# A change to a kernel

A Trainium2 kernel in raw Bass. Each change is traced through the code before it is run; then its result is given, and at the end why.

## The inputs

The reference program's inputs, by name, type and shape:

~~~text
x: float32 [6250, 256]
src: int32 [200000]
dst: int32 [200000]
edge_attr_96: float32 [200000, 96]
L0_gnn_u: float32 [8, 64]
L0_gnn_W1: float32 [608, 1024]
L0_gnn_b1: float32 [1024]
L0_gnn_W2: float32 [1024, 256]
L0_gnn_b2: float32 [256]
L0_mix_W_qkv: float32 [256, 768]
L0_mix_b_qkv: float32 [768]
L0_mix_W_out: float32 [256, 256]
L0_mix_b_out: float32 [256]
L0_ffn_attention_mask: float32 [8, 1, 1, 512]
L0_ffn_wr: float32 [256, 1]
L0_ffn_br: float32 [1]
L0_ffn_w1: float32 [256, 1024]
L0_ffn_b1: float32 [1024]
L0_ffn_w2: float32 [1024, 256]
L0_ffn_b2: float32 [256]
~~~

## The kernel

This version passes the check below. Parts that the changes do not touch are left out, as marked.

~~~python
import numpy as np
import concourse.bass as bass
from concourse import mybir
from concourse.alu_op_type import AluOpType as ALU
from contextlib import ExitStack
ACT = mybir.ActivationFunctionType
f32 = mybir.dt.float32
i32 = mybir.dt.int32
f32r = mybir.dt.float32r
FMAX = float(np.finfo(np.float32).max)
P = 128
NODES, NF = 6250, 256
EDGES, EF = 200000, 96
HID = 1024
GF = 64
TILES = -(-NODES // P)
GT = 4
GROUPS = TILES // GT
LAST = NODES - (TILES - 1) * P
SIDE = 448
EPAD = SIDE * SIDE
R = EPAD // P
Q = R // 4
# ... lines 24 to 30 stand in the diff
SLAST = SEL - (STILES - 1) * P
TAIL = 3 * EF - 2 * P
AW = 2 * P + 3 * TAIL
AGG = 2 * EF
BL = 5
EPS = 1e-5
KF = NF // P
KH = HID // P
# ... lines 39 to 43 left out
    return nc.tensor.matmul(out, ll, rh, start=False, stop=stop)
def build(nc, x, dstp, edges, u, W1, b1, W2, b2, Wqkv, bqkv, Wout, bout, wr, br, w1, fb1, w2, fb2, out):
# ... lines 46 to 53 stand in the diff
    keep = ExitStack()
    with keep:
        ksb = lambda n, s, d=f32: keep.enter_context(nc.sbuf_tensor(n, s, d))
        ident = ksb("ident", [P, P])
        ones = ksb("ones", [P, P])
        shift = ksb("shift", [P, P])
        corner = ksb("corner", [P, P])
# ... lines 61 to 72 stand in the diff
        fsum = ksb("fsum", [P, TILES])
        ridx = ksb("ridx", [P, TILES])
        s_out = keep.enter_context(nc.semaphore("d_out"))
        with ExitStack() as ctx:
            sb = lambda n, s, d=f32: ctx.enter_context(nc.sbuf_tensor(n, s, d))
            ps = lambda n, s: ctx.enter_context(nc.psum_tensor(n, s, f32))
# ... lines 79 to 90 stand in the diff
            q2s = sb("q2s", [P, TILES])
            q4s = sb("q4s", [P, TILES])
            rq = sb("rq", [P, TILES])
            M = sb("M", [P, KF, NF])
# ... lines 95 to 131 left out
            a1, a2, a3 = (sb(f"a{i}", [P, TILES]) for i in range(3))
# ... lines 133 to 137 left out
            s_dst = sem("s_dst")
            s_load = [sem(f"s_load{i}") for i in range(XB)]
# ... lines 140 to 148 stand in the diff
            s_v = sem("s_v")
            s_stat = sem("s_stat")
# ... lines 151 to 170 left out
            s_fr = [sem(f"s_fr{i}") for i in range(2 * BL)]
            s_fs = sem("s_fs")
# ... lines 173 to 182 left out
            s_ba = sem("s_ba")
            s_bs = sem("s_bs")
# ... lines 185 to 199 stand in the diff
            qT1 = dprv[:, 0:KF * GT * P].bitcast(f32).rearrange("p (c n) -> p c n", c=KF)
            sq = (qT, qT1, xT, kc[:, 0:KF, :])
            stage = (bs, k2, xn[0], xn[1])
            def shape(g):
                return (1, LAST) if isinstance(g, int) and g == GROUPS else (GT, P)
# ... lines 205 to 209 left out
            def _(sp):
                sp.dma_start(dcur[:, :], dcur_v).then_inc(s_dst, 16)
                sp.dma_start(dprv[:, :], dprv_v).then_inc(s_dst, 16)
                for b in range(XB):
                    if b == 2:
                        sp.wait_ge(s_stat, 4 * GT)
                    sp.dma_start(xb[b][:, :, :, :].rearrange("p q i f -> p (q i) f"),
                                 ev[:, b * T:(b + 1) * T, :]).then_inc(s_load[b], 16)
                def dump_and_load(c, b, load):
                    sp.wait_ge(s_sum, c * TQ + TQ + 1)
                    sp.wait_ge(s_max, c * TQ + TQ + 1)
                    sp.dma_start(scan_v[:, quads(c), :], ob[b % OB][:, :, :]).then_inc(s_dump[b % OB], 16)
# ... lines 222 to 232 stand in the diff
            def _(pool):
                nc.gpsimd.memset(ident[:, :], 0.0).then_inc(s_id, 1)
# ... lines 235 to 241 left out
                for m, b in ((shift, 1), (corner, 1 - P)):
# ... lines 243 to 259 stand in the diff
                    pool.wait_ge(s_col, n)
                    pool.sem_inc(s_turn, 1)
# ... lines 262 to 287 stand in the diff
                def step(ins, wait=True):
                    nv[0] += 1
                    ins.then_inc(s_v, 1)
                    if wait:
                        dve.wait_ge(s_v, nv[0])
# ... lines 293 to 305 stand in the diff
                step(nc.vector.tensor_copy(node[:, :], nodei[:, :]))
# ... lines 307 to 309 left out
                dve.sem_inc(s_cbc, 1)
                def centre_weights():
# ... lines 312 to 321 left out
                    for c in range(KF):
                        for h in range(2):
                            w_ = Wqk[:, c, h * NF:(h + 1) * NF]
                            step(nc.vector.tensor_scalar(w_, w_, wm[:, 2 * c + h:2 * c + h + 1], None, ALU.subtract), False)
                    for h in range(2):
                        w_ = bqk[0:1, h * NF:(h + 1) * NF]
# ... lines 328 to 354 left out
                def deviations():
# ... lines 356 to 362 left out
                    dve.sem_inc(s_ln, 1)
                def rows_of_last_edges():
# ... lines 365 to 369 left out
                    dve.sem_inc(s_ridx, 1)
                def bias_row():
                    dve.wait_ge(s_wv, 2)
                    step(nc.vector.tensor_copy(brow[0][0:1, :], psR[0:1, 0:NF]))
# ... lines 374 to 391 stand in the diff
                    dve.wait_ge(s_tree, c * 4 + 4)
                    for q in range(TQ):
# ... lines 394 to 400 stand in the diff
                def key_norm(g, nt, rows):
# ... lines 402 to 428 left out
                with dve.Fori(1, 4) as h:
                    eight(h)
                for c in range(32, CHUNKS):
                    edge_chunk(c, c % XB, c // XB)
# ... lines 433 to 439 stand in the diff
                        dve.wait_ge(s_at, 4)
                        step(nc.vector.tensor_scalar(a1[:, :], q2s[:, :], 1e-7, None, ALU.add))
                        step(nc.vector.reciprocal(a2[:, :], a1[:, :]))
                        step(nc.vector.tensor_tensor(a3[:, :], sd[:, :], a2[:, :], ALU.mult))
# ... lines 444 to 446 left out
                        dve.sem_inc(s_fac, 1)
                dve.wait_ge(s_max, CHUNKS * TQ + 1)
                dve.wait_ge(s_sum, CHUNKS * TQ + 1)
                step(nc.vector.tensor_copy(ends[:, :], ob[0][:, TQ - 1, :]))
                dve.wait_ge(s_fs, TILES)
# ... lines 452 to 454 left out
            def _(act):
                act.dma_start(crow[0:1, :], rows_v[1:SIDE + 1, SIDE - 1:SIDE].rearrange("a b -> b a"), allow_slow_non_contiguous=True).then_inc(s_crow, 16)
# ... lines 457 to 529 left out
                def squares(g, t):
# ... lines 531 to 536 left out
                    col = bass.ds(k, 1)
# ... lines 538 to 638 left out
            def _(pe):
# ... lines 640 to 670 left out
                def queries_and_keys(g, t):
# ... lines 672 to 679 left out
                    for c in range(KF):
                        ins = nc.tensor.matmul(o, xT[:, c, t * P:t * P + rows], Wqk[:, c, :], start=False, stop=(c == KF - 1))
# ... lines 682 to 693 left out
                def key_products(g, e, t):
# ... lines 695 to 697 left out
                    s_, e_ = isinstance(g, int) and g == 0 and t == 0, isinstance(g, int) and g == GROUPS
# ... lines 699 to 701 left out
                def turn(g, e):
# ... lines 703 to 710 left out
                    for t in range(GT):
# ... lines 712 to 723 left out
                        for c in range(KF):
                            ins = nc.tensor.transpose(psT[(nt + t) % 2][:, c * P:c * P + rows], q2[0:rows, t, c * P:(c + 1) * P],
# ... lines 726 to 740 left out
                for c in range(KF):
                    ins = nc.tensor.matmul(psC[:, 510 + c:511 + c], krow[0:1, NF + c * P:NF + (c + 1) * P], ones[0:1, 0:1],
                                           start=True, stop=True)
                ins.then_inc(s_pt, 1)
                for d in range(KF):
# ... lines 746 to 748 left out
                    ins = nc.tensor.matmul(o, bqk[0:1, 2 * NF + d * P:2 * NF + (d + 1) * P], krow[0:1, 0:NF], start=False, stop=True)
                ins.then_inc(s_pt, 1)
                pe.wait_ge(s_at, 5)
                for c in range(KF):
                    for d in range(KF):
                        ins = nc.tensor.matmul(psQ[0][:, c * NF:(c + 1) * NF], WvT[:, d, c * P:(c + 1) * P], Wo[:, d, :],
# ... lines 755 to 757 left out
                def attention(g, e, n):
                    nt, rows = shape(g)
                    pe.wait_ge(s_ap[e], n)
                    for t in range(nt):
# ... lines 762 to 764 left out
                        for c in range(KF):
                            ins = nc.tensor.matmul(psT[t % 2][0:rows, 0:NF], sq[e][:, c, t * P:t * P + rows], M[:, c, :],
                                                   start=(c == 0), stop=(c == KF - 1))
                        ins.then_inc(s_qm, 1)
# ... lines 769 to 774 left out
        ctx2 = ExitStack()
        wsb = lambda n, s: [ctx2.enter_context(nc.sbuf_tensor(n + h, s, f32r)) for h in ("_hi", "_lo")]
        W1f = wsb("W1f", [P, 4, HID])
# ... lines 778 to 794 stand in the diff
            ps = lambda n, s: ctx.enter_context(nc.psum_tensor(n, s, f32))
            sem = lambda n: ctx.enter_context(nc.semaphore(n))
            rW1f = sb("rW1f", [P, 4, HID])
            rW1t = sb("rW1t", [3 * TAIL + 2, HID])
# ... lines 799 to 807 left out
            cT = sb("cT", [EF, 4, P])
# ... lines 809 to 816 stand in the diff
            psB = [ps(f"psB{i}", [P, 512]) for i in range(3)]
            s_v = sem("p_v")
# ... lines 819 to 823 left out
            s_cro = sem("p_cro")
# ... lines 825 to 833 left out
            def _(sp):
# ... lines 835 to 838 left out
                for i in range(3):
# ... lines 840 to 846 stand in the diff
                sp.wait_ge(s_cro, 16)
                sp.wait_ge(s_b1o, 32)
            @block.scalar
            def _(act):
                act.dma_start(W1u[:, :], W1[NF + 3 * EF:NF + 3 * EF + GF, :]).then_inc(s_wu, 16)
# ... lines 852 to 861 left out
                nc.scalar.copy(W1t[0:3 * TAIL, :], rW1t[0:3 * TAIL, :]).then_inc(s_hi, 1)
# ... lines 863 to 874 left out
            def _(pe):
# ... lines 876 to 886 left out
                for h in range(2):
                    ins = nc.tensor.transpose(psD[:, h * P:h * P + EF], cs[:, h, :], ident[0:EF, 0:EF])
                ins.then_inc(s_t, 1)
            @block.vector
            def _(dve):
                nv = [0]
                def step(ins, wait=True):
                    nv[0] += 1
                    ins.then_inc(s_v, 1)
                    if wait:
                        dve.wait_ge(s_v, nv[0])
                nc.vector.tensor_scalar(diag[:, :], ident[:, :], keepc[:, 0:1], None, ALU.mult).then_inc(s_diag, 1)
# ... lines 899 to 901 left out
                step(nc.vector.tensor_copy(cT[:, 3, :], psC[0:EF, P:2 * P]))
                step(nc.vector.tensor_scalar(cT[:, 1, :], cT[:, 0, :], 0.5, 2.0, ALU.subtract, ALU.mult))
                step(nc.vector.tensor_scalar(cT[:, 1, :], cT[:, 1, :], FMAX, None, ALU.mult))
                nc.vector.tensor_tensor_scan(cs[:, 0, :], cT[:, 1, :], cT[:, 2, :], -FMAX, ALU.min, ALU.max).then_inc(s_scan, 1)
# ... lines 906 to 948 stand in the diff
                for i in range(2):
# ... lines 950 to 954 left out
                nc.vector.tensor_tensor(b1l[0:1, :], b1s[0:1, :], b1h[0:1, :].bitcast(f32), ALU.subtract).then_inc(s_b1s, 1)
# ... lines 956 to 964 left out
        with ExitStack() as ctx:
            sb = lambda n, s, d=f32: ctx.enter_context(nc.sbuf_tensor(n, s, d))
            ps = lambda n, s: ctx.enter_context(nc.psum_tensor(n, s, f32))
            sem = lambda n: ctx.enter_context(nc.semaphore(n))
            pair = lambda n, s: [sb(n + h, s, f32r) for h in ("_hi", "_lo")]
            xTr = [sb(f"xTr{i}", [P, KF, GT * P]) for i in range(2)]
            xTs = pair("xTs", [P, KF, GT * P])
# ... lines 972 to 977 stand in the diff
            x2 = sb("x2", [P, GT, NF])
# ... lines 979 to 998 left out
            s_am = sem("b_am")
            s_turn = sem("b_turn")
            s_as = sem("b_as")
# ... lines 1002 to 1015 left out
            s_y = sem("b_y")
# ... lines 1017 to 1023 stand in the diff
            block = ctx.enter_context(nc.Block())
            @block.sync
            def _(sp):
                def load(g, e):
                    nt, rows = shape(g)
                    n = nt * rows
                    sp.dma_start(xTr[e][:, :, 0:n], xT_d[bass.ds(g, 1), :, :, 0:n].rearrange("o p c n -> p (o c) n")).then_inc(s_ld[e], 16)
                    sp.dma_start(bg[e][0:rows, 0:nt, :],
                                 base_d[bass.ds(g * GT * P, n), :].rearrange("(t p) f -> p t f", p=rows)).then_inc(s_lb[e], 16)
                    sp.dma_start(tg[e][0:rows, 0:nt, :],
                                 att_d[bass.ds(g * GT * P, n), :].rearrange("(t p) f -> p t f", p=rows)).then_inc(s_lb[e], 16)
# ... lines 1035 to 1060 left out
            @block.gpsimd
            def _(pool):
# ... lines 1063 to 1070 stand in the diff
                    gather_rows(e, nt, rows)
                def add_attention(g, e, n):
# ... lines 1073 to 1086 left out
                gather(GROUPS, 0)
# ... lines 1088 to 1121 stand in the diff
                    cols, r = slice(t * P, t * P + rows), slice(2 * TAIL, 3 * TAIL)
                    nc.vector.tensor_tensor(aggT[1][:, :, cols],
                                            psA[t % 2][:, 0:2 * P].rearrange("p (c n) -> p c n", c=2)[:, :, 0:rows],
                                            aggT[0][:, :, cols].bitcast(f32), ALU.subtract).then_inc(s_al, 1)
                    nc.vector.tensor_tensor(tailT[r, cols], psA[t % 2][r, 2 * P:2 * P + rows], tailT[r, cols].bitcast(f32),
                                            ALU.subtract).then_inc(s_al, 1)
                def nodes_low(g, e):
# ... lines 1129 to 1131 left out
                    nc.vector.tensor_tensor(xTs[1][:, :, n], xTr[e][:, :, n], xTs[0][:, :, n].bitcast(f32), ALU.subtract).then_inc(s_xl, 1)
                def relu_low(g, m):
# ... lines 1134 to 1136 left out
                    nc.vector.scalar_tensor_tensor(hT[1][:, m, n], psH[m % 4][:, n], 0.0, hT[0][:, m, n].bitcast(f32),
                                                   ALU.max, ALU.subtract).then_inc(s_rl, 1)
# ... lines 1139 to 1175 left out
                def finish(g, t):
# ... lines 1177 to 1183 left out
                    nc.vector.tensor_scalar(yr[r, t, 2 * NF:YROW], wst[r, t:t + 1].broadcast_to([rows, YROW - 2 * NF]), wrb[r, NF:NF + 1],
                                            None, ALU.add).then_inc(s_fin, 1)
                    if t == nt - 1:
# ... lines 1187 to 1196 stand in the diff
                def turn(g, e, h):
# ... lines 1198 to 1204 stand in the diff
                        if m >= GT and (not isinstance(g, int) or g >= 1):
                            finish(g - 1, m - GT)
                    after = shape(g + 1)[0] if nxt else 0
# ... lines 1208 to 1283 left out
            def _(pe):
                pe.wait_ge(s_one, 1)
# ... lines 1286 to 1293 stand in the diff
                            f = min(P, AW - i * P)
                            ins = nc.tensor.transpose(psA[t % 2][0:f, i * P:i * P + rows], agg[0:rows, t, i * P:i * P + f],
                                                      ident[0:rows, 0:rows])
                        ins.then_inc(s_A, 1)
                def hidden(g):
# ... lines 1299 to 1301 left out
                    for m in range(KH):
                        if not isinstance(g, int) or g * KH + m >= 4:
                            pe.wait_ge(s_rl, g * KH + m - 3)
                        o, w_ = psH[m % 4][:, n], slice(m * P, (m + 1) * P)
# ... lines 1306 to 1311 left out
                        ins = nc.tensor.matmul(o, W1t[:, w_], tailT[:, n], start=False, stop=True)
                        ins.then_inc(s_h, 1)
                def output(g, t):
# ... lines 1315 to 1317 left out
                    o, cols = psO[t % 2][0:rows, 0:NF], slice(t * P, t * P + rows)
                    for m in range(KH):
                        if t == 0:
                            pe.wait_ge(s_rl, g * KH + m + 1)
                        ins = split3(nc, o, [h_[:, m, cols] for h_ in hT], [w[:, m, :] for w in W2s], m == 0, m == KH - 1)
# ... lines 1323 to 1346 left out
        yg = [ctx3.enter_context(nc.sbuf_tensor(f"yg{i}", [P, GT, YROW], f32)) for i in range(2)]
# ... lines 1348 to 1395 left out
            first = sb("first", [P, STILES])
# ... lines 1397 to 1457 left out
                def step(ins):
                    nv[0] += 1
                    ins.then_inc(s_v, 1)
                    dve.wait_ge(s_v, nv[0])
# ... lines 1462 to 1590 left out
            def shape(g):
                return (1, SLAST) if g == SGROUPS else (GT, P)
# ... lines 1593 to 1731 left out
~~~

## The check

Each version is built for the chip and then run in the instruction-level simulator with its race detector on. The run must end, and the outputs must be finite and agree with the reference within bounds. A version can fail by a data race, a semaphore race, a deadlock, NaN or inf, wrong values, a read of memory that it has not written, or a refusal by the build. The simulator fills memory that was never written with NaN and refuses most reads of bytes that still belong to an earlier tile.

## Change 1, to the kernel above

~~~diff
--- before.py
+++ after.py
@@ -24,7 +24,7 @@
 T = 32
 TQ = T // 4
 CHUNKS = R // T
-XB, MB, OB = 4, 2, 2
+XB, OB = 4, 2
 SEL = NODES // 2 - 1
 STILES = -(-SEL // P)
 SGROUPS = STILES // GT
@@ -46,8 +46,8 @@
     dram = lambda n, s, d=f32: nc.dram_tensor(n, s, d).ap()
     xT_d = dram("xT_d", (GROUPS + 1, P, KF, GT * P))
     qT_d = dram("qT_d", (GROUPS + 1, P, KF, GT * P))
-    scan_d = dram("scan_d", (P * Q, AGG))
-    carry_d = dram("carry_d", (P, AGG))
+    scan_d = dram("scan_d", (P * Q + 1, AGG))
+    carry_d = dram("carry_d", (P + 1, AGG))
     base_d = dram("base_d", (NODES, NF))
     att_d = dram("att_d", (NODES, NF))
     yrow_d = dram("yrow_d", (NODES, YROW))
@@ -61,12 +61,13 @@
         node = ksb("node", [P, TILES])
         Eend = ksb("Eend", [P, TILES])
         Sbeg = ksb("Sbeg", [P, TILES])
-        idx = ksb("idx", [P, 3, TILES], i32)
-        iRaw, iScan, iCarry = (idx[:, i, :] for i in range(3))
+        idx = ksb("idx", [P, 4, TILES], i32)
+        iHead, iTail, iScan, iCarry = (idx[:, i, :] for i in range(4))
         has = ksb("has", [P, TILES])
         rcnt = ksb("rcnt", [P, TILES])
-        kSel = ksb("kSel", [P, 5, TILES])
-        mSel = ksb("mSel", [P, 5, TILES])
+        kSel = ksb("kSel", [P, TILES, 6])
+        mSel = ksb("mSel", [P, TILES, 6])
+        neutral = ksb("neutral", [1, AGG])
         wgt = ksb("wgt", [P, TILES])
         keepc = ksb("keepc", [P, 1])
         ends = ksb("ends", [P, AGG])
@@ -79,12 +80,10 @@
             sem = lambda n: ctx.enter_context(nc.semaphore(n))
             dcur = sb("dcur", [P, R], i32)
             dprv = sb("dprv", [P, R], i32)
-            kTri = sb("kTri", [P, Q, 3])
-            pTri = sb("pTri", [P, Q, 3])
             kQ = sb("kQ", [P, Q])
             mQ = sb("mQ", [P, Q])
             xb = [sb(f"xb{i}", [P, TQ, 4, EF]) for i in range(XB)]
-            mx = [sb(f"mx{i}", [P, TQ, 3, EF]) for i in range(MB)]
+            mxs = [sb(f"mx{i}", [P, TQ, 2, EF]) for i in range(2)]
             ob = [sb(f"ob{i}", [P, TQ, AGG]) for i in range(OB)]
             xg = [sb(f"xg{i}", [P, GT, NF]) for i in range(2)]
             xn = [sb(f"xn{i}", [P, GT, NF]) for i in range(2)]
@@ -140,9 +139,8 @@
             s_dump = [sem(f"s_dump{i}") for i in range(OB)]
             s_const = sem("s_const")
             s_wload = sem("s_wload")
-            s_masks = sem("s_masks")
-            s_pen = sem("s_pen")
-            s_mul = sem("s_mul")
+            s_neutral = sem("s_neutral")
+            s_neutral_out = sem("s_neutral_out")
             s_tree = sem("s_tree")
             s_max = sem("s_max")
             s_sum = sem("s_sum")
@@ -185,15 +183,14 @@
             s_bo = sem("s_bo")
             s_fac = sem("s_fac")
             s_act = sem("s_act")
-            s_pairs = sem("s_pairs")
             s_pc0 = sem("s_pc0")
             s_id = sem("s_id")
             s_xs = [sem(f"s_xs{i}") for i in range(4)]
             ev = edges.rearrange("(p r) f -> p r f", r=R)
             dcur_v = dstp[SIDE:SIDE + EPAD].rearrange("(p r) -> p r", r=R)
-            dprv_v = dstp[SIDE - 1:SIDE - 1 + EPAD].rearrange("(p r) -> p r", r=R)
+            dprv_v = dstp[SIDE - 4:SIDE - 4 + EPAD].rearrange("(p r) -> p r", r=R)
             rows_v = dstp.rearrange("(a b) -> a b", b=SIDE)
-            scan_v = scan_d.rearrange("(p q) f -> p q f", q=Q)
+            scan_v = scan_d[0:P * Q, :].rearrange("(p q) f -> p q f", q=Q)
             def quads(c):
                 return bass.ds(c * TQ, TQ)
             bs = dcur[:, 0:GT * NF].bitcast(f32).rearrange("p (t f) -> p t f", t=GT)
@@ -222,11 +219,15 @@
                     if load:
                         sp.dma_start(xb[b][:, :, :, :].rearrange("p q i f -> p (q i) f"),
                                      ev[:, bass.ds(c * T + XB * T, T), :]).then_inc(s_load[b], 16)
+                sp.wait_ge(s_neutral, 2)
+                sp.dma_start(scan_d[P * Q:P * Q + 1, :], neutral[0:1, :]).then_inc(s_neutral_out, 16)
+                sp.dma_start(carry_d[P:P + 1, :], neutral[0:1, :]).then_inc(s_neutral_out, 16)
                 with sp.Fori(0, 11) as g:
                     for b in range(XB):
                         dump_and_load(g * XB + b, b, True)
                 for c in range(44, CHUNKS):
                     dump_and_load(c, c % XB, c + XB < CHUNKS)
+                sp.wait_ge(s_neutral_out, 32)
                 sp.wait_ge(s_dump[0], 16 * 25)
                 sp.wait_ge(s_dump[1], 16 * 24)
             @block.gpsimd
@@ -243,17 +244,6 @@
                     nc.gpsimd.affine_select(out=m[:, :], in_=m[:, :], compare_op=ALU.not_equal, fill=1.0, base=b,
                                             pattern=[[-1, P]], channel_multiplier=1).then_inc(s_id, 1)
                 nc.gpsimd.iota(nodei[:, :], pattern=[[P, TILES]], base=0, channel_multiplier=1).then_inc(s_const, 1)
-                pool.wait_ge(s_masks, 1)
-                def mask(c, b, g):
-                    pool.wait_ge(s_load[b], g * 16 + 16)
-                    if not isinstance(c, int) or c >= MB:
-                        pool.wait_ge(s_max, c * TQ - TQ * MB + TQ + 1)
-                    x3 = xb[b][:, :, 0:3, :]
-                    k = kTri[:, quads(c), :].rearrange("p q (i o) -> p q i o", o=1).broadcast_to([P, TQ, 3, EF])
-                    p_ = pTri[:, quads(c), :].rearrange("p q (i o) -> p q i o", o=1).broadcast_to([P, TQ, 3, EF])
-                    nc.gpsimd.tensor_tensor(mx[b % MB][:, :, :, :], x3, p_, ALU.add).then_inc(s_pen, 1)
-                    pool.wait_ge(s_pen, c + 1)
-                    nc.gpsimd.tensor_tensor(x3, x3, k, ALU.mult).then_inc(s_mul, 1)
                 def columns(j, e):
                     nc.gpsimd.tensor_copy(rcol[e][:, :], ridxi[:, bass.ds(j * BL, BL)]).then_inc(s_col, 1)
                 def rows(b, n):
@@ -262,26 +252,17 @@
                     nc.gpsimd.indirect_dma_start(
                         out=fr[b][:, :], out_offset=None, in_=rows_v,
                         in_offset=bass.IndirectOffsetOnAxis(ap=rcol[b // BL][:, b % BL:b % BL + 1], axis=0)).then_inc(s_fr[b], 16)
-                for g in range(2):
-                    for b in range(XB):
-                        mask(g * XB + b, b, g)
                 pool.wait_ge(s_ridx, 1)
-                for g in range(2, 4):
-                    columns(g - 2, g % 2)
+                for j in range(2):
+                    columns(j, j)
                     for b in range(BL):
-                        if b < XB:
-                            mask(g * XB + b, b, g)
-                        rows((g % 2) * BL + b, g - 1)
-                with pool.Fori(2, 6) as h:
+                        rows(j * BL + b, j + 1)
+                with pool.Fori(1, 5) as h:
                     for e in range(2):
+                        pool.wait_ge(s_fs, h * (2 * BL) + e * BL - BL)
+                        columns(h * 2 + e, e)
                         for b in range(BL):
-                            if b < XB:
-                                mask(h * (2 * XB) + e * XB + b, b, h * 2 + e)
-                            if b == 0:
-                                pool.wait_ge(s_fs, h * (2 * BL) + e * BL - 3 * BL)
-                                columns(h * 2 + e - 2, e)
-                            rows(e * BL + b, h * 2 + e - 1)
-                mask(CHUNKS - 1, 0, 12)
+                            rows(e * BL + b, h * 2 + e + 1)
             @block.vector
             def _(dve):
                 nv = [0]
@@ -293,13 +274,12 @@
                 dve.wait_ge(s_dst, 32)
                 cq = dcur[:, :].rearrange("p (q i) -> p q i", i=4)
                 pq = dprv[:, :].rearrange("p (q i) -> p q i", i=4)
-                step(nc.vector.tensor_tensor(kTri[:, :, :], cq[:, :, 0:3], cq[:, :, 3:4].broadcast_to([P, Q, 3]), ALU.is_equal), False)
-                step(nc.vector.tensor_tensor(kQ[:, :], pq[:, :, 0], cq[:, :, 3], ALU.is_equal))
-                step(nc.vector.tensor_scalar(pTri[:, :, :], kTri[:, :, :], 1.0, FMAX, ALU.subtract, ALU.mult), False)
+                step(nc.vector.tensor_tensor(kQ[:, :], pq[:, :, 0], cq[:, :, 3], ALU.is_equal), False)
+                step(nc.vector.tensor_tensor(keepc[:, :], dprv[:, 0:1], dcur[:, R - 1:R], ALU.is_equal))
                 step(nc.vector.tensor_scalar(mQ[:, :], kQ[:, :], 0.5, 2.0, ALU.subtract, ALU.mult))
                 step(nc.vector.tensor_scalar(mQ[:, :], mQ[:, :], FMAX, None, ALU.mult))
-                step(nc.vector.tensor_tensor(keepc[:, :], dprv[:, 0:1], dcur[:, R - 1:R], ALU.is_equal))
-                dve.sem_inc(s_masks, 1)
+                nc.vector.memset(neutral[0:1, 0:EF], -FMAX).then_inc(s_neutral, 1)
+                nc.vector.memset(neutral[0:1, EF:AGG], 0.0).then_inc(s_neutral, 1)
                 nc.vector.memset(ob[1][:, TQ - 1, 0:EF], -FMAX).then_inc(s_max, 1)
                 nc.vector.memset(ob[1][:, TQ - 1, EF:AGG], 0.0).then_inc(s_sum, 1)
                 dve.wait_ge(s_const, 3)
@@ -374,18 +354,14 @@
                     step(nc.vector.tensor_tensor(brow[1][0:1, :], psR[0:1, 0:NF], brow[0][0:1, :].bitcast(f32), ALU.subtract))
                     dve.sem_inc(s_bw, 1)
                 def edge_chunk(c, b, g):
-                    X, m, o, oprev = xb[b], mx[b % MB], ob[b % OB], ob[(b + 1) % OB]
-                    dve.wait_ge(s_mul, c + 1)
-                    dve.wait_ge(s_pen, c + 1)
-                    nc.vector.tensor_tensor(m[:, :, 0, :], m[:, :, 0, :], m[:, :, 1, :], ALU.max).then_inc(s_tree, 1)
-                    nc.vector.tensor_tensor(m[:, :, 2, :], m[:, :, 2, :], X[:, :, 3, :], ALU.max).then_inc(s_tree, 1)
+                    X, mx, o, oprev = xb[b], mxs[b % 2], ob[b % OB], ob[(b + 1) % OB]
                     xp = X[:, :, :, :].rearrange("p q (h two) f -> p q h two f", two=2)
-                    for h in range(2):
-                        ins = nc.vector.tensor_tensor(X[:, :, 2 * h, :], X[:, :, 2 * h, :], X[:, :, 2 * h + 1, :], ALU.add)
-                        ins.then_inc(s_pairs, 1)
+                    dve.wait_ge(s_load[b], g * 16 + 16)
+                    nc.vector.tensor_tensor(mx[:, :, :, :], xp[:, :, :, 0, :], xp[:, :, :, 1, :], ALU.max).then_inc(s_tree, 1)
+                    dve.wait_ge(s_tree, c * 4 + 1)
+                    nc.vector.tensor_tensor(xp[:, :, :, 0, :], xp[:, :, :, 0, :], xp[:, :, :, 1, :], ALU.add).then_inc(s_tree, 1)
+                    nc.vector.tensor_tensor(mx[:, :, 0, :], mx[:, :, 0, :], mx[:, :, 1, :], ALU.max).then_inc(s_tree, 1)
                     dve.wait_ge(s_tree, c * 4 + 2)
-                    nc.vector.tensor_tensor(m[:, :, 0, :], m[:, :, 0, :], m[:, :, 2, :], ALU.max).then_inc(s_tree, 1)
-                    dve.wait_ge(s_pairs, c * 2 + 2)
                     nc.vector.tensor_tensor(X[:, :, 0, :], X[:, :, 0, :], X[:, :, 2, :], ALU.add).then_inc(s_tree, 1)
                     if not isinstance(c, int) or c >= OB:
                         dve.wait_ge(s_dump[b % OB], g * 32 + (b // OB) * 16)
@@ -394,7 +370,7 @@
                         prev = oprev[:, TQ - 1, :] if q == 0 else o[:, q - 1, :]
                         dve.wait_ge(s_max, c * TQ + q + 1)
                         nc.vector.scalar_tensor_tensor(o[:, q, 0:EF], prev[:, 0:EF], mQ[:, bass.ds(c * TQ + q, 1)],
-                                                       m[:, q, 0, :], ALU.min, ALU.max).then_inc(s_max, 1)
+                                                       mx[:, q, 0, :], ALU.min, ALU.max).then_inc(s_max, 1)
                         dve.wait_ge(s_sum, c * TQ + q + 1)
                         nc.vector.scalar_tensor_tensor(o[:, q, EF:AGG], prev[:, EF:AGG], kQ[:, bass.ds(c * TQ + q, 1)],
                                                        X[:, q, 0, :], ALU.mult, ALU.add).then_inc(s_sum, 1)
@@ -433,7 +409,7 @@
                     if c in (32, 35, 38):
                         g = GROUPS - (38 - c) // 3
                         key_norm(g, *shape(g))
-                    if c == 40:
+                    if c == 42:
                         dve.wait_ge(s_at, 3)
                         step(nc.vector.tensor_scalar(kcol[:, 2:4], kcol[:, 0:2], 1e-12, float(np.sqrt(float(NODES))), ALU.max, ALU.mult))
                         step(nc.vector.reciprocal(kcol[:, 4:6], kcol[:, 2:4]))
@@ -778,17 +754,18 @@
         W1t = ctx2.enter_context(nc.sbuf_tensor("W1t", [3 * TAIL + 2, HID], f32r))
         W2s = wsb("W2s", [P, KH, NF])
         wrb = ctx2.enter_context(nc.sbuf_tensor("wrb", [P, NF + 1], f32))
-        graw, gscan, gcar = ([ctx2.enter_context(nc.sbuf_tensor(f"{n}{i}", [P, GT, w_], f32)) for i in range(2)]
-                             for n, w_ in (("graw", 4 * EF), ("gscan", AGG), ("gcar", AGG)))
-        ic = [ctx2.enter_context(nc.sbuf_tensor(f"ic{i}", [P, 3, GT], i32)) for i in range(2)]
+        graw = [ctx2.enter_context(nc.sbuf_tensor(f"graw{i}", [P, GT, 8, EF], f32)) for i in range(2)]
+        grow = [ctx2.enter_context(nc.sbuf_tensor(f"grow{i}", [P, GT, 2, AGG], f32)) for i in range(2)]
+        ic = [ctx2.enter_context(nc.sbuf_tensor(f"ic{i}", [P, 4, GT], i32)) for i in range(2)]
         s_ga = [ctx2.enter_context(nc.semaphore(f"b_ga{i}")) for i in range(2)]
         s_ic = ctx2.enter_context(nc.semaphore("b_ic"))
         raw_v = edges.rearrange("(q i) f -> q (i f)", i=4)
         def gather_rows(e, nt, rows):
             for t in range(nt):
-                for i, (buf, src) in enumerate(((graw, raw_v), (gscan, scan_d), (gcar, carry_d))):
+                for i, (to, src) in enumerate(((graw[e][0:rows, t, 0:4, :], raw_v), (graw[e][0:rows, t, 4:8, :], raw_v),
+                                               (grow[e][0:rows, t, 0, :], scan_d), (grow[e][0:rows, t, 1, :], carry_d))):
                     nc.gpsimd.indirect_dma_start(
-                        out=buf[e][0:rows, t, :], out_offset=None, in_=src,
+                        out=to.rearrange("p i f -> p (i f)") if i < 2 else to, out_offset=None, in_=src,
                         in_offset=bass.IndirectOffsetOnAxis(ap=ic[e][0:rows, i, t:t + 1], axis=0)).then_inc(s_ga[e], 16)
         with ExitStack() as ctx:
             sb = lambda n, s, d=f32: ctx.enter_context(nc.sbuf_tensor(n, s, d))
@@ -809,8 +786,8 @@
             cs = sb("cs", [EF, 2, P])
             cr = sb("cr", [P, AGG])
             a1, a2, a3, a4, a5 = (sb(f"p{i}", [P, TILES]) for i in range(5))
-            ai = sb("ai", [P, TILES], i32)
-            quad, place, full, upto, part = (sb(n, [P, TILES]) for n in ("quad", "place", "full", "upto", "part"))
+            ai, si, ci = (sb(n, [P, TILES], i32) for n in ("ai", "si", "ci"))
+            quad, head, first, full, part = (sb(n, [P, TILES]) for n in ("quad", "head", "first_", "full", "part"))
             psC = ps("psC2", [P, 512])
             psD = ps("psD", [P, 512])
             psS = ps("psS", [P, 512])
@@ -840,7 +817,7 @@
                     sp.dma_start(rW1t[i * TAIL:(i + 1) * TAIL, :], W1[4 * P:4 * P + TAIL, :]).then_inc(s_wl[2], 16)
                 sp.dma_start(rW2[:, :, :], W2.rearrange("(c p) n -> p c n", p=P)).then_inc(s_wl[3], 16)
                 sp.wait_ge(s_cr, 2)
-                sp.dma_start(carry_d, cr[:, :]).then_inc(s_cro, 16)
+                sp.dma_start(carry_d[0:P, :], cr[:, :]).then_inc(s_cro, 16)
                 sp.wait_ge(s_b1s, 4)
                 sp.dma_start(rW1t[3 * TAIL:3 * TAIL + 1, :], b1h[0:1, :].bitcast(f32)).then_inc(s_b1o, 16)
                 sp.dma_start(rW1t[3 * TAIL + 1:3 * TAIL + 2, :], b1l[0:1, :].bitcast(f32)).then_inc(s_b1o, 16)
@@ -906,43 +883,52 @@
                 nc.vector.tensor_tensor_scan(cs[:, 1, :], cT[:, 0, :], cT[:, 3, :], 0.0, ALU.mult, ALU.add).then_inc(s_scan, 1)
                 dve.wait_ge(s_sh, 1)
                 step(nc.vector.tensor_copy(Sbeg[:, :], psS[:, 0:TILES]))
-                step(nc.vector.tensor_tensor(a2[:, :], Eend[:, :], Sbeg[:, :], ALU.subtract), False)
-                step(nc.vector.tensor_scalar(a1[:, :], Eend[:, :], 1.0, 0.0, ALU.subtract, ALU.max))
-                step(nc.vector.tensor_copy(ai[:, :], a1[:, :]), False)
+                step(nc.vector.tensor_scalar(a1[:, :], Sbeg[:, :], 3.0, None, ALU.add), False)
+                step(nc.vector.tensor_copy(ai[:, :], Eend[:, :]), False)
+                step(nc.vector.tensor_copy(si[:, :], Sbeg[:, :]), False)
+                step(nc.vector.tensor_tensor(a2[:, :], Eend[:, :], Sbeg[:, :], ALU.subtract))
+                step(nc.vector.tensor_copy(ci[:, :], a1[:, :]), False)
+                step(nc.vector.tensor_scalar(iTail, ai[:, :], 2, None, ALU.logical_shift_right), False)
+                step(nc.vector.tensor_scalar(iHead, si[:, :], 2, None, ALU.logical_shift_right), False)
                 step(nc.vector.tensor_scalar(has[:, :], a2[:, :], 0.0, None, ALU.is_gt))
-                step(nc.vector.tensor_scalar(iRaw, ai[:, :], 2, None, ALU.logical_shift_right))
-                step(nc.vector.tensor_copy(quad[:, :], iRaw), False)
+                step(nc.vector.tensor_scalar(ci[:, :], ci[:, :], 2, None, ALU.logical_shift_right), False)
+                step(nc.vector.tensor_copy(quad[:, :], iTail), False)
+                step(nc.vector.tensor_copy(head[:, :], iHead))
+                step(nc.vector.tensor_copy(first[:, :], ci[:, :]), False)
+                step(nc.vector.tensor_scalar(a3[:, :], quad[:, :], 1.0, 0.0, ALU.subtract, ALU.max))
                 dve.wait_ge(s_t, 2)
                 for h in range(2):
                     nc.vector.tensor_copy(cr[:, h * EF:(h + 1) * EF], psD[:, h * P:h * P + EF]).then_inc(s_cr, 1)
-                dve.wait_ge(s_v, nv[0])
-                step(nc.vector.scalar_tensor_tensor(place[:, :], quad[:, :], -4.0, a1[:, :], ALU.mult, ALU.add))
-                step(nc.vector.tensor_scalar(full[:, :], place[:, :], 3.0, None, ALU.is_equal))
-                step(nc.vector.tensor_tensor(upto[:, :], quad[:, :], full[:, :], ALU.add))
-                step(nc.vector.tensor_scalar(a3[:, :], upto[:, :], 1.0, 0.0, ALU.subtract, ALU.max))
                 step(nc.vector.tensor_scalar(a5[:, :], a3[:, :], 1.0 / Q, None, ALU.mult), False)
-                step(nc.vector.tensor_copy(iScan, a3[:, :]))
-                step(nc.vector.tensor_copy(ai[:, :], a5[:, :]))
-                step(nc.vector.tensor_copy(part[:, :], ai[:, :]))
+                step(nc.vector.tensor_tensor(full[:, :], first[:, :], quad[:, :], ALU.is_lt))
+                step(nc.vector.tensor_copy(ai[:, :], a5[:, :]), False)
+                step(nc.vector.scalar_tensor_tensor(a1[:, :], a3[:, :], -float(P * Q), full[:, :], ALU.add, ALU.mult))
+                step(nc.vector.tensor_copy(part[:, :], ai[:, :]), False)
+                step(nc.vector.tensor_scalar(iScan, a1[:, :], float(P * Q), None, ALU.add))
                 step(nc.vector.scalar_tensor_tensor(a4[:, :], part[:, :], -float(Q), a3[:, :], ALU.mult, ALU.add))
                 step(nc.vector.scalar_tensor_tensor(part[:, :], a4[:, :], float(Q), part[:, :], ALU.is_ge, ALU.add), False)
                 step(nc.vector.tensor_scalar(a5[:, :], a4[:, :], 0.0, None, ALU.is_lt))
                 step(nc.vector.tensor_tensor(part[:, :], part[:, :], a5[:, :], ALU.subtract))
-                step(nc.vector.tensor_scalar(a3[:, :], part[:, :], 1.0, 0.0, ALU.subtract, ALU.max))
-                step(nc.vector.tensor_copy(iCarry, a3[:, :]))
+                step(nc.vector.scalar_tensor_tensor(a4[:, :], part[:, :], float(Q), first[:, :], ALU.mult, ALU.is_gt), False)
+                step(nc.vector.tensor_scalar(a3[:, :], part[:, :], -float(P + 1), None, ALU.add))
+                step(nc.vector.tensor_tensor(a3[:, :], a3[:, :], a4[:, :], ALU.mult))
+                step(nc.vector.tensor_scalar(iCarry, a3[:, :], float(P), None, ALU.add), False)
+                step(nc.vector.tensor_scalar(iTail, iTail, EPAD // 4 - 1, None, ALU.min), False)
+                step(nc.vector.tensor_scalar(iHead, iHead, EPAD // 4 - 1, None, ALU.min))
                 dve.sem_inc(s_idx, 1)
+                step(nc.vector.scalar_tensor_tensor(a1[:, :], quad[:, :], -4.0, Eend[:, :], ALU.mult, ALU.add), False)
                 step(nc.vector.scalar_tensor_tensor(a3[:, :], quad[:, :], -4.0, Sbeg[:, :], ALU.mult, ALU.add), False)
-                step(nc.vector.scalar_tensor_tensor(a4[:, :], upto[:, :], -4.0, Sbeg[:, :], ALU.mult, ALU.add), False)
-                step(nc.vector.scalar_tensor_tensor(a5[:, :], part[:, :], -float(R), Sbeg[:, :], ALU.mult, ALU.add), False)
-                step(nc.vector.tensor_scalar(a2[:, :], a2[:, :], 1.0, None, ALU.max), False)
-                step(nc.vector.scalar_tensor_tensor(full[:, :], full[:, :], 0.0, has[:, :], ALU.is_equal, ALU.mult))
+                step(nc.vector.scalar_tensor_tensor(a4[:, :], head[:, :], -4.0, Sbeg[:, :], ALU.mult, ALU.add), False)
+                step(nc.vector.tensor_tensor(a5[:, :], head[:, :], quad[:, :], ALU.is_lt), False)
+                step(nc.vector.tensor_scalar(a2[:, :], a2[:, :], 1.0, None, ALU.max))
+                step(nc.vector.scalar_tensor_tensor(a5[:, :], a4[:, :], 0.0, a5[:, :], ALU.is_gt, ALU.mult), False)
                 step(nc.vector.reciprocal(rcnt[:, :], a2[:, :]), False)
                 for i in range(3):
-                    step(nc.vector.scalar_tensor_tensor(kSel[:, i, :], place[:, :], float(i), full[:, :], ALU.is_ge, ALU.mult), False)
-                step(nc.vector.scalar_tensor_tensor(kSel[:, 3, :], a4[:, :], -1.0, has[:, :], ALU.is_le, ALU.mult), False)
-                step(nc.vector.scalar_tensor_tensor(kSel[:, 4, :], a5[:, :], 0.0, has[:, :], ALU.is_lt, ALU.mult))
+                    step(nc.vector.tensor_scalar(kSel[:, :, 3 + i], a1[:, :], float(i), None, ALU.is_gt), i == 2)
                 for i in range(3):
-                    step(nc.vector.scalar_tensor_tensor(kSel[:, i, :], a3[:, :], float(i), kSel[:, i, :], ALU.is_le, ALU.mult), i == 2)
+                    step(nc.vector.scalar_tensor_tensor(kSel[:, :, 3 + i], a3[:, :], float(i), kSel[:, :, 3 + i], ALU.is_le, ALU.mult), False)
+                for i in range(3):
+                    step(nc.vector.scalar_tensor_tensor(kSel[:, :, i], a4[:, :], float(i + 1), a5[:, :], ALU.is_le, ALU.mult), i == 2)
                 step(nc.vector.tensor_scalar(mSel[:, :, :], kSel[:, :, :], 0.5, 2.0, ALU.subtract, ALU.mult))
                 step(nc.vector.tensor_scalar(mSel[:, :, :], mSel[:, :, :], FMAX, None, ALU.mult))
                 dve.wait_ge(s_b1, 2)
@@ -972,6 +958,7 @@
             bg = [sb(f"bg{i}", [P, GT, NF]) for i in range(2)]
             tg = [sb(f"tg{i}", [P, GT, NF]) for i in range(2)]
             agg = sb("agg", [P, GT, AW])
+            kept = sb("kept", [P, GT, 6, EF])
             aggT = pair("aggT", [P, 2, GT * P])
             tailT = sb("tailT", [3 * TAIL + 2, GT * P], f32r)
             hT = pair("hT", [P, KH, GT * P])
@@ -1017,7 +1004,8 @@
             s_res = sem("b_res")
             s_st = sem("b_st")
             NVA = 14
-            NAS = 7
+            NAM = 6
+            NAS = 8
             NFIN = 2
             def shape(g):
                 return (1, LAST) if isinstance(g, int) and g == GROUPS else (GT, P)
@@ -1063,8 +1051,8 @@
                 def gather(g, e):
                     nt, rows = shape(g)
                     if not isinstance(g, int) or g >= 2:
-                        pool.wait_ge(s_am, g * (6 * GT) - 6 * GT)
-                        pool.wait_ge(s_as, g * (NAS * GT) - NAS * GT)
+                        pool.wait_ge(s_am, g * NAM - NAM)
+                        pool.wait_ge(s_as, g * NAS - NAS)
                     nc.gpsimd.tensor_copy(ic[e][0:rows, :, 0:nt], idx[0:rows, :, bass.ds(g * GT, nt)]).then_inc(s_ic, 1)
                     pool.wait_ge(s_ic, g + 1)
                     pool.sem_inc(s_turn, 1)
@@ -1088,34 +1076,51 @@
                 add_attention(GROUPS, 0, 7 * 32)
             @block.vector
             def _(dve):
-                def aggregate(g, e, h, t):
-                    nt, rows = shape(g)
-                    if t == 0:
-                        dve.wait_ge(s_ga[e], h * (48 * GT) + 48 * nt)
+                def aggregate(g, e, h, part):
+                    nt, rows = shape(g)
+                    r, ts = slice(0, rows), slice(0, nt)
+                    cols = bass.ds(g * GT, nt)
+                    am0, as0 = g * NAM, g * NAS
+                    raw = graw[e][r, ts, 1:7, :]
+                    msel, ksel = (s_[r, cols, :].rearrange("p t (i o) -> p t i o", o=1).broadcast_to([rows, nt, 6, EF]) for s_ in (mSel, kSel))
+                    each = lambda s_: s_[r, cols].rearrange("p (t o) -> p t o", o=1)
+                    if part == 0:
+                        dve.wait_ge(s_ga[e], h * (64 * GT) + 64 * nt)
+                        if not isinstance(g, int) or g >= 1:
+                            dve.wait_ge(s_am, am0)
+                        nc.vector.tensor_tensor(kept[r, ts, :, :], raw, msel, ALU.min).then_inc(s_am, 1)
+                    elif part == 1:
+                        dve.wait_ge(s_am, am0 + 1)
+                        nc.vector.tensor_tensor(raw, raw, ksel, ALU.mult).then_inc(s_as, 1)
+                    elif part == 2:
+                        nc.vector.tensor_tensor(kept[r, ts, 0:3, :], kept[r, ts, 0:3, :], kept[r, ts, 3:6, :], ALU.max).then_inc(s_am, 1)
+                        dve.wait_ge(s_as, as0 + 1)
+                        nc.vector.tensor_tensor(graw[e][r, ts, 1:4, :], graw[e][r, ts, 1:4, :], graw[e][r, ts, 4:7, :], ALU.add).then_inc(s_as, 1)
+                    elif part == 3:
+                        dve.wait_ge(s_am, am0 + 2)
+                        nc.vector.tensor_tensor(kept[r, ts, 0:2, :], kept[r, ts, 0:2, :], grow[e][r, ts, :, 0:EF], ALU.max).then_inc(s_am, 1)
+                        dve.wait_ge(s_as, as0 + 2)
+                        nc.vector.tensor_tensor(graw[e][r, ts, 1:3, :], graw[e][r, ts, 1:3, :], grow[e][r, ts, :, EF:AGG], ALU.add).then_inc(s_as, 1)
+                        dve.wait_ge(s_am, am0 + 3)
+                        nc.vector.tensor_tensor(kept[r, ts, 0, :], kept[r, ts, 0, :], kept[r, ts, 1, :], ALU.max).then_inc(s_am, 1)
+                        dve.wait_ge(s_as, as0 + 3)
+                        nc.vector.tensor_tensor(graw[e][r, ts, 1, :], graw[e][r, ts, 1, :], graw[e][r, ts, 2, :], ALU.add).then_inc(s_as, 1)
+                    else:
+                        am, asum = agg[r, ts, EF:2 * EF], agg[r, ts, 0:EF]
                         if not isinstance(g, int) or g >= 1:
                             dve.wait_ge(s_A, g * GT)
-                    col = bass.ds(g * GT + t, 1)
-                    src = [graw[e][0:rows, t, i * EF:(i + 1) * EF] for i in range(3)]
-                    mxs = src + [gscan[e][0:rows, t, 0:EF], gcar[e][0:rows, t, 0:EF]]
-                    sms = src + [gscan[e][0:rows, t, EF:AGG], gcar[e][0:rows, t, EF:AGG]]
-                    am, asum = agg[0:rows, t, EF:2 * EF], agg[0:rows, t, 0:EF]
-                    for i in range(5):
-                        mcol, kcol_ = mSel[0:rows, i, col], kSel[0:rows, i, col]
-                        if i == 0:
-                            nc.vector.tensor_scalar(am, mxs[0], mcol, None, ALU.min).then_inc(s_am, 1)
-                            nc.vector.tensor_scalar(asum, sms[0], kcol_, None, ALU.mult).then_inc(s_as, 1)
-                        else:
-                            dve.wait_ge(s_am, g * (6 * GT) + 6 * t + i)
-                            nc.vector.scalar_tensor_tensor(am, mxs[i], mcol, am, ALU.min, ALU.max).then_inc(s_am, 1)
-                            dve.wait_ge(s_as, g * (NAS * GT) + NAS * t + i)
-                            nc.vector.scalar_tensor_tensor(asum, sms[i], kcol_, asum, ALU.mult, ALU.add).then_inc(s_as, 1)
-                    dve.wait_ge(s_am, g * (6 * GT) + 6 * t + 5)
-                    nc.vector.tensor_scalar(am, am, has[0:rows, col], None, ALU.mult).then_inc(s_am, 1)
-                    dve.wait_ge(s_as, g * (NAS * GT) + NAS * t + 5)
-                    nc.vector.tensor_scalar(agg[0:rows, t, 2 * EF:3 * EF], asum, rcnt[0:rows, col], None, ALU.mult).then_inc(s_as, 1)
-                    nc.vector.tensor_scalar(agg[0:rows, t, 3 * EF:AW].rearrange("p (c f) -> p c f", c=2),
-                                            agg[0:rows, t, EF - TAIL:EF].rearrange("p (c f) -> p c f", c=1).broadcast_to([rows, 2, TAIL]),
-                                            rcnt[0:rows, col], None, ALU.mult).then_inc(s_as, 1)
+                        dve.wait_ge(s_am, am0 + 4)
+                        nc.vector.tensor_tensor(am, kept[r, ts, 0, :], kept[r, ts, 2, :], ALU.max).then_inc(s_am, 1)
+                        dve.wait_ge(s_as, as0 + 4)
+                        nc.vector.tensor_tensor(asum, graw[e][r, ts, 1, :], graw[e][r, ts, 3, :], ALU.add).then_inc(s_as, 1)
+                        dve.wait_ge(s_am, am0 + 5)
+                        nc.vector.tensor_tensor(am, am, each(has).broadcast_to([rows, nt, EF]), ALU.mult).then_inc(s_am, 1)
+                        dve.wait_ge(s_as, as0 + 5)
+                        nc.vector.tensor_tensor(agg[r, ts, 2 * EF:3 * EF], asum, each(rcnt).broadcast_to([rows, nt, EF]), ALU.mult).then_inc(s_as, 1)
+                        for i in range(2):
+                            lo = 3 * EF + i * TAIL
+                            nc.vector.tensor_tensor(agg[r, ts, lo:lo + TAIL], agg[r, ts, EF - TAIL:EF],
+                                                    each(rcnt).broadcast_to([rows, nt, TAIL]), ALU.mult).then_inc(s_as, 1)
                 def aggregates_low(g, t):
                     nt, rows = shape(g)
                     dve.wait_ge(s_ah, g * (2 * GT) + 2 * t + 2)
@@ -1187,10 +1192,10 @@
                         nc.vector.tensor_scalar(wgt[r, bass.ds(g * GT, nt)], wst[r, 0:nt], wrb[r, NF:NF + 1], None, ALU.add)
                 nc.vector.memset(wgt[:, :], 0.0).then_inc(s_u, 1)
                 dve.wait_ge(s_u, 1)
-                for t in range(GT):
-                    aggregate(0, 0, 0, t)
-                    if t >= 2:
-                        aggregates_low(0, t - 2)
+                for part in range(5):
+                    aggregate(0, 0, 0, part)
+                for t in range(2):
+                    aggregates_low(0, t)
                 nodes_low(0, 0)
                 aggregates_low(0, 2)
                 aggregates_low(0, 3)
@@ -1198,7 +1203,7 @@
                     nxt = not isinstance(g, int) or g < GROUPS
                     for m in range(KH):
                         relu_low(g, m)
-                        if m < GT and nxt and m < shape(g + 1)[0]:
+                        if m < 5 and nxt:
                             aggregate(g + 1, 1 - e, h + e, m)
                         if m == GT - 2 and (not isinstance(g, int) or g >= 1):
                             deviation(g - 1)
@@ -1286,8 +1291,9 @@
                 def transposes(g, tiles):
                     nt, rows = shape(g)
                     for t in tiles:
-                        pe.wait_ge(s_am, g * (6 * GT) + 6 * t + 6)
-                        pe.wait_ge(s_as, g * (NAS * GT) + NAS * t + NAS)
+                        if t == 0:
+                            pe.wait_ge(s_am, g * NAM + NAM)
+                            pe.wait_ge(s_as, g * NAS + NAS)
                         if not isinstance(g, int) or g * GT + t >= 2:
                             pe.wait_ge(s_al, g * (2 * GT) + 2 * t - 2)
                         for i in range(3):
~~~

### Trace

1. Hunks in order.
- Constants: MB goes; XB=4, OB=2. DRAM: `scan_d` and `carry_d` gain a row, P*Q and P.
- Kept SBUF: `idx` has four planes (head, tail, scan, carry), `kSel`/`mSel` become [P, TILES, 6], `neutral` is new.
- Edge block SBUF: `kTri`, `pTri` go, `mxs` replaces `mx`. Semaphores `s_masks`, `s_pen`, `s_mul`, `s_pairs` go, `s_neutral`, `s_neutral_out` come. `dprv_v` shifts from -1 to -4.
- SP writes the neutral rows. Pool drops `mask` and rewrites its row loops. DVE drops the triple masks, moves `keepc`, and gets a new tree. `c == 40` becomes 42.
- `graw` holds 8 edge rows, `grow` holds scan and carry, `ic` has four planes, and there are four gathers per tile.
- Setup block: new index and selector arithmetic.
- Main block: `kept`, NAM=6, NAS=8, `aggregate` in five parts over a whole group, PE waits at t == 0.

2. Meaning of the scan. P=128, R=1568, Q=392, TQ=8, CHUNKS=49. `kQ` now compares dst[4q-4] with dst[4q+3], so with sorted destinations quad q keeps the previous value only if both quads belong wholly to one node. For a node whose first full quad is f=ceil(Sbeg/4), edge 4f-4 belongs to another node, so the scan restarts at f. Scan at `quad`-1 therefore holds exactly the full quads within that partition. `keepc` compares dst[pR-4] with dst[pR+R-1], the same rule for a whole partition. The definition is consistent.

3. Indices. Tail is Eend>>2, head is Sbeg>>2, `first` is (Sbeg+3)>>2. `iScan` = (a3-50176)*full+50176: quad-1 when first<quad, otherwise row 50176. Example: Sbeg=5, Eend=22 gives head 1, first 2, quad 5, scan row 4, quads 2 to 4. For carry, `part*Q > first` selects part-1, otherwise 129 cancels to row 128. Without full quads, quad-1 < first, so the comparison is false. With quad=0, part=0 and it is false too. Values stay below 2^24, which the Trainium skill's VectorE page gives as exact. Raw rows are clamped to 50175. All indices are in bounds.

4. Do the selectors count each edge once? Tail slots need a1>i and a3<=i, i=0..2, where a1=Eend-4quad. Head slots need a4<=i+1, a4>0 and head<quad, for edges 1..3. In the example the head takes edges 5,6,7 (a4=1), the scan 8..19, the tail 20,21. Sbeg=Eend selects nothing. Sbeg=5, Eend=7 has head=quad=1: the head is off and the tail takes places 1,2. `graw[..., 1:7, :]` is head edges 1..3 then tail edges 0..2, in kSel order, and gather i=0 uses `iHead`. Each edge is counted once.

5. Setup chain with `wait=False`. The Trainium skill's VectorE page says DRAIN does not make a same-engine read-after-write safe, so each needs a wait. a1, ai, si are waited by a2's step; ci, iTail, iHead by `has`; ci's shift and quad by `head`. `first` is issued after that and waited by a3. a5 and full are both waited before the ai copy and the a1 formula. ai is waited by a1 before the part copy; part by iScan before a4. The part correction is waited by a5, a4 and a3 by `part - (P+1)`, and iCarry with both clamps by the iHead step, before `s_idx`. Next a1, a3, a4, a5 are waited by a2; the tail kSel by i == 2; its masking and the head slots by the last i == 2; then mSel twice. The removed explicit `dve.wait_ge(s_v, nv[0])` covered a False step; here a3's step waits itself. Closed.

6. Edge tree. Chunk 0: max into `mx` (tree 1), wait 1, pair sum in place (2), second max (3), wait 2, X0+=X2 (4), wait 4. The in-place sum overwrites only after the max read. Could op 3 satisfy the wait for op 2? VectorE is strict FIFO by the TensorE page, so the count 2 means op 2. Chunk 20: b=0, g=5, `s_load[0]` wait 96 is the sixth load. Chunk 48: b=0, g=12, wait 208, the thirteenth. `mxs[b % 2]` was last read by the scans of c-2; chunk c-1's first waits, (c-1)*8+1 on s_max, cover them. SP reloads after s_max and s_sum reach c*8+9, past every reader. The dump wait at c=20 is 5*32=160, ten dumps of ob[0], correct.

7. Removed Pool masks. Nothing printed waits on their semaphores any more. Old loop trip h waited `s_fs` 10h+5e-15; with h shifted by one this is 10h+5e-5, as now. `rows` gets n=2h+e+1 and columns 2h+e; trips 1..4 reach column group 9, 50 columns. They match the old values. Moving the factor block to chunk 42 still puts it after the key norm at 38 and before the final waits. Which engine consumes `s_fac`, and when, is left out.

8. Neutral rows. Two memsets bring `s_neutral` to 2 after `s_dst`, a wait SP has already fed, and DVE does not need any dump by then. SP issues both DMAs and waits 32, the full count of both, before the block ends. `scan_v` covers rows 0..50175 and `carry_d[0:P]` leaves row 128 alone. Does a gather find unwritten data? Every row 0..128 and 0..50176 has a writer; the early gather's own waits are left out.

9. Group gathers. Each tile gives four DMAs, 64 counts. Group 5: e=1, h=2, wait 2*256+256=768, three full groups on that side. Group 12: h=6, nt=1, wait 1600=6*256+64. Reuse at g waits s_am (g-1)*6 and s_as (g-1)*8, meaning group g-2 is finished. Closed.

10. `aggregate`. s_am: min, max, max, max, am, has product = 6. s_as: multiply, three adds, asum, mean, two tails = 8. The multiply in place waits am0+1, so `kept` has read raw. Part 2's max relies on the same wait from part 1. Part 3 waits am0+2/as0+2, then +3; part 4 waits +4, then +5. `kept` index 2 and graw index 3 survive from part 2 to part 4. `kept` is reused only after s_am reaches am0, all of the earlier group. `agg` is rewritten after s_A reaches 4g. Operands have at most three free dimensions, all in SBUF.

11. Can PE and DVE lock? Part 4 of g+1 now runs at m=4, after relu_low(g,4), which needs hidden(g) up to m=4. The printed part of `hidden` holds no transposes; the call order in PE's turn is left out. If transposes(g+1) follow hidden(g), all parts are reachable. The prologue issues all five parts before aggregates_low(0,0), and PE's tile 2 waits s_al 2, which that gives. Group 12 runs five parts even though it has one tile, so PE's 78 and 104 are reached. Tiles after 0 rely on PE's earlier wait at t == 0.

12. Space. The edge block shrinks. The main block gains 12288 B in `graw`, 9216 B in `kept` and about 1.4 KiB of kept tensors. Printed large tensors there are near 186000 B; `yr` and the small ones are left out, so no total can be formed. The usable size is about 208 KiB, so some room is visible but not proven.

13. No fault follows from the printed lines. The riskiest new access is the in-place multiply of `raw` beside the min that reads it; `dve.wait_ge(s_am, am0 + 1)` closes it. What remains open is main-block space, PE's call order, the `s_fac` consumer and the early gather's waits. The forecast is a pass.

Verdict before the run: it passes the check (chance of passing: 80 in 100).

### Result

The version passed the check. It also gave the right result on a Trainium2 chip.

## Why change 1 passed

A near version failed with a data race:

~~~text
RaceCondition: Single-core race (core 0)
WRITE(mx) without proper synchronization with prior op READ(mx) which is DVE instruction #174, but this WRITE is only synchronized with DVE instructions through #173.
Prior Instruction I-637 : DVE TensorScalarPtr wait:S[s_max]>=32 out=[dt.float32@ob1_set+1344:[[1536, 128], [1, 96]]] in=[dt.float32@ob1_set+1152:[[1536, 128], [1, 96]], dt.float32@mQ_set+31:[[392, 128], [1, 1]], dt.float32@mx_set+1344:[[1536, 128], [1, 96]]] op0=AluOpType.min reverse0=False op1=AluOpType.max reverse1=False apply_transpose=False is_tensor_scalar_addr=False is_scalar_tensor_tensor=True is_tensor_tensor_scan=False negate_second_output=False  update:S[s_max]++1
[cut]
~~~

From that version to this one:

~~~diff
--- before.py
+++ after.py
@@ -84,5 +84,5 @@
             mQ = sb("mQ", [P, Q])
             xb = [sb(f"xb{i}", [P, TQ, 4, EF]) for i in range(XB)]
-            mx = sb("mx", [P, TQ, 2, EF])
+            mxs = [sb(f"mx{i}", [P, TQ, 2, EF]) for i in range(2)]
             ob = [sb(f"ob{i}", [P, TQ, AGG]) for i in range(OB)]
             xg = [sb(f"xg{i}", [P, GT, NF]) for i in range(2)]
@@ -355,5 +355,5 @@
                     dve.sem_inc(s_bw, 1)
                 def edge_chunk(c, b, g):
-                    X, o, oprev = xb[b], ob[b % OB], ob[(b + 1) % OB]
+                    X, mx, o, oprev = xb[b], mxs[b % 2], ob[b % OB], ob[(b + 1) % OB]
                     xp = X[:, :, :, :].rearrange("p q (h two) f -> p q h two f", two=2)
                     dve.wait_ge(s_load[b], g * 16 + 16)
~~~

The easiest place to break is the next chunk's first write of the tree buffer. It waits only on the load semaphore before `nc.vector.tensor_tensor(mx[:, :, :, :], ...)`, and nothing there waits for the previous chunk's last scan.

With one `mx`, that failed. The prior instruction reads `mx` at offset 1344 = 7*192 and `mQ` column 31. That makes it the q=7 max scan of chunk 3, waiting for `s_max` 32 and raising it to 33. The later write to `mx` is synchronized only through #173, not #174. It is likely chunk 4's first max, since the message cuts off before naming it.

Here `mxs = [...]` with `mxs[b % 2]` puts chunk 4 in the other buffer. Chunk 5 reuses chunk 3's buffer, and chunk 4's q=0 scan has by then waited `s_max` for 4*8+1 = 33, the last scan's increment. In general chunk c-1's first scan waits (c-1)*8+1, the final count of chunk c-2.

The deciding rule is that on VectorE an overwrite needs a wait or an explicit drain covering an earlier instruction's read. It comes from the message. The Trainium skill's VectorE page supports a wait for same-engine read-after-write. The near version on the chip is not run.

The trace in hindsight. The forecast was right. Step 6 decided it: "chunk c-1's first waits, (c-1)*8+1 on s_max, cover them"; in the near version the last reader of `mx` was chunk c-1's own last scan, which these waits do not cover.

Step 10's count holds. It lists "min, max, max, max, am, has product = 6", where `am` is the max that part 4 writes. The code has four maxes: one in part 2, two in part 3, one in part 4. With the min and the `has` product that makes 6, so NAM holds.

Steps 7, 8, 11 and 12 left the `s_fac` consumer, the early gather's waits, PE's call order and the space total to omitted lines. The pass settles these for this build and simulator run.

To carry over. When a cross-engine producer and its buffer-reuse wait are removed and the same engine now writes the buffer first, check which already executed wait covers the last reader, and whether one buffer or two makes that wait come early enough.
